# A change to a kernel

A Trainium2 kernel in Tile. Each change is traced through the code before it is run; then its result is given, and at the end why.

## The inputs

The reference program's inputs, by name, type and shape:

~~~text
x: float32 [16, 256, 512]
cond_2048: float32 [16, 512]
L0_cond_Wq: float32 [256, 256]
L0_cond_Wo: float32 [256, 256]
L2_cond_W_ih: float32 [512, 1536]
L2_cond_W_hh: float32 [512, 1536]
L2_cond_b_ih: float32 [1536]
L2_cond_b_hh: float32 [1536]
L3_cond_Wq: float32 [256, 256]
L3_cond_Wk: float32 [256, 256]
L3_cond_Wv: float32 [256, 256]
L3_cond_b: float32 [1]
~~~

## The kernel

This version passes the check below. Parts that the changes do not touch are left out, as marked.

~~~python
from contextlib import ExitStack
import numpy as np
import concourse.bass as bass
import concourse.tile as tile
from concourse import mybir
from concourse._compat import with_exitstack
F32 = mybir.dt.float32
U32 = mybir.dt.uint32
AF = mybir.ActivationFunctionType
ALU = mybir.AluOpType
AX = mybir.AxisListType
PSUM = bass.MemoryType.PSUM
P = 128
NEG = -1e30
B, D, T = 16, 256, 512
H0, DK0, R0 = 8, 32, 64
H3, DK3, R3 = 16, 16, 32
ROOM = 288
TAPS = 16
WIN = 32
PART = 16
EARLY = 4
def host_constants():
    cols, parts, at = {}, [], 0
    def put(name, a):
# ... lines 26 to 29 left out
        parts.append(full)
# ... lines 31 to 70 left out
    sections("3", H3, DK3, R3)
    selC = np.zeros((P, 2, P), np.float32)
    for gp in range(2):
        for r in range(P):
            if r % R3 < DK3:
                selC[r, gp, 64 * gp + DK3 * (r // R3) + r % R3] = 1.0
    put("selC", selC.reshape(P, 2 * P))
    slot, sub = np.arange(P) % R3, np.arange(P) // R3
    extra = [DK3, 0]
    for q in range(2):
        e, mine = extra[q], (slot // DK3 == q)
# ... lines 82 to 86 left out
    gsel = np.zeros((P, P), np.float32)
    for base in (0, 32, 64):
        for j in range(4):
            gsel[base + j, 32 * j : 32 * j + 32] = 1.0
            gsel[base + 4 + j, 32 * j : 32 * j + 32] = 1.0
    put("gsel", gsel)
    return np.concatenate(parts, axis=1), cols
# ... lines 94 to 124 left out
        self.engine, self.dur, self.prio, self.deps, self.takes, self.emit, self.mode, self.calls = engine, dur, prio, deps, takes, emit, mode, calls
        self.frees, self.users, self.end = [], [], None
class Plan:
# ... lines 128 to 133 left out
    def lay(self, places, base):
        self.places, self.base = iter(places), base
    def add(self, engine, dur, after, emit, mode=None, calls=1):
        prio = self.base + next(self.places)
# ... lines 138 to 141 left out
    def order(self):
# ... lines 143 to 147 left out
        at, out, mode = {}, [], None
# ... lines 149 to 152 left out
        def begin(n):
# ... lines 154 to 157 left out
            for res, _ in n.takes:
# ... lines 159 to 165 left out
        while ready:
            starts = [(t, n) for n in ready if (n.engine != "PE" or n is head) and (t := begin(n)) is not None]
            assert starts, "no instruction can go on"
            first = min(t for t, _ in starts)
# ... lines 170 to 174 left out
            for res in {r: 0 for r, _ in n.takes}:
                mine = [s for r, s in n.takes if r is res]
                for slot, i in zip(mine, res.pick(len(mine), t)):
# ... lines 178 to 181 left out
            if n.engine == "PE":
# ... lines 183 to 185 left out
                elif t > busy:
# ... lines 187 to 204 left out
def tile_kernel(ctx: ExitStack, tc: tile.TileContext, x, cond, Wq0, Wo0, W_ih, W_hh, b_ih, b_hh,
# ... lines 206 to 208 left out
    KC = D // P
    NT = T // P
    cpool = ctx.enter_context(tc.tile_pool(name="cpool", bufs=1))
    late, general = cols["late"], cols["general"]
    C = {0: cpool.tile([P, general], F32, tag="consts", name="C")}
    nc.sync.dma_start(out=C[0], in_=consts[:, 0:general])
    def cst(name):
        rows, at, n = cols[name]
        base = max(c for c in (0, general, late) if c <= at)
        return C[base][0:rows, at - base : at - base + n]
    ident = cst("ident")
    condT = cpool.tile([P, NT, B], F32, tag="condT", name="condT")
    posT = cpool.tile([P, NT, B], F32, tag="posT", name="posT")
    keysT = cpool.tile([P, B], F32, tag="keysT", name="keysT")
    tables = [nc.dram_tensor(f"table{b}", (ROOM, D), F32, kind="Internal").ap() for b in range(B)]
    togo = cpool.tile([P, NT, B], U32, tag="togo", name="togo")
    onem_dram = nc.dram_tensor("onem", (B, T), F32, kind="Internal").ap()
    flag = cpool.tile([1, 1], mybir.dt.int32, tag="flag", name="flag")
    xT = cpool.tile([P, NT, B, D], F32, tag="xT", name="xT")
    w3 = ctx.enter_context(tc.tile_pool(name="w3", bufs=1))
    upto_recurrence = ctx.enter_context(ExitStack())
    ypool = upto_recurrence.enter_context(tc.tile_pool(name="ypool", bufs=1))
    yw = [ypool.tile([P, NT, B, WIN], F32, tag=f"yw{i}", name=f"yw{i}") for i in range(2)]
    whh = cpool.tile([P, NT, 3 * T], F32, tag="whh", name="whh")
    gbias = cpool.tile([72, P], F32, tag="gbias", name="gbias")
    nbias = cpool.tile([P, NT], F32, tag="nbias", name="nbias")
    wih = cpool.tile([P, NT, 3 * T], F32, tag="wih", name="wih")
    sent_rows = {}
    def send(b, f):
        one = nc.gpsimd.indirect_dma_start(tables[b], bass.IndirectOffsetOnAxis(togo[:, f, b : b + 1], 0), xT[:, f, b], None,
                                           bounds_check=ROOM - 1, oob_is_err=False)
        others = sent_rows.setdefault(b, [])
        for other in others:
            tc.declare_no_dep(one.ins, other.ins, reason="rows of a table are sent to places that differ")
        others.append(one)
    def fetch_table(b, c0, tile_):
        if c0 == 0:
            got = nc.sync.dma_start(out=tile_[:, 0:2], in_=tables[b][0 : 2 * P].rearrange("(c p) d -> p c d", p=P))
        else:
            got = nc.sync.dma_start(out=tile_[0 : ROOM - 2 * P, 2], in_=tables[b][2 * P : ROOM])
        for one in sent_rows[b]:
            tc.add_manual_dep(got.ins, one.ins.name, mybir.DependencyInfo(mybir.DependencyClass.Sync, mybir.DependencyReason.DATA),
# ... lines 251 to 256 left out
    def load_square(pool, w, name, t=None):
        t = pool.tile([P, KC, D], F32, tag=name, name=name) if t is None else t
        nc.sync.dma_start(out=t, in_=w.rearrange("(oc p) c -> p oc c", p=P))
        return t
    def transposed(psm, wnat, oc, kc, name):
        ps = psm.tile([P, T], F32, tag="psm", name=name)
        nc.tensor.transpose(ps[:, 0:P], wnat[:, oc, kc * P : (kc + 1) * P], ident)
        return ps
    def projection(psm, wnat, flat, padded, R, dk, name):
        if padded is not None:
            nc.vector.memset(padded, 0.0)
        for oc in range(KC):
            for kc in range(KC):
                ps = transposed(psm, wnat, oc, kc, f"{name}t{oc}{kc}")
                if flat is not None:
                    nc.scalar.copy(flat[:, kc, oc * P : (oc + 1) * P], ps[:, 0:P])
                if padded is not None:
                    nh = P // dk
                    dst = padded[:, kc, oc * nh * R : (oc + 1) * nh * R].rearrange("p (h r) -> p h r", r=R)
                    nc.vector.tensor_copy(dst[:, :, 0:dk], ps[:, 0:P].rearrange("p (h i) -> p h i", i=dk))
    ENG = {mybir.EngineType.PE, mybir.EngineType.DVE, mybir.EngineType.Activation, mybir.EngineType.Pool}
    LEAD = 5
    class Attention:
        def __init__(self, es, n, H, dk, R, n_tiles, n_small, homes=None, e_homes=None):
# ... lines 281 to 284 left out
            self.work = es.enter_context(tc.tile_pool(name=f"work{n}", bufs=2))
            pS = es.enter_context(tc.tile_pool(name=f"pS{n}", bufs=1, space=PSUM))
            self.pS = [pS.tile([P, 2, T], F32, tag=f"pS{i}", name=f"pS{n}_{i}") for i in range(n_tiles)]
            self.at = 0
            self.pav = es.enter_context(tc.tile_pool(name=f"pav{n}", bufs=1, space=PSUM))
            self.psm = es.enter_context(tc.tile_pool(name=f"psm{n}", bufs=n_small, space=PSUM))
            hold = es.enter_context(tc.tile_pool(name=f"hold{n}", bufs=1))
# ... lines 292 to 295 left out
            for i in range(2):
                v = hold.tile([P, NT * H * R], F32, tag=f"v{i}", name=f"v{n}_{i}") if homes is None else homes[i]
# ... lines 298 to 301 left out
                m = hold.tile([P, NT * P], F32, tag=f"nm{i}", name=f"nm{n}_{i}") if homes is None else homes[2 + i]
# ... lines 303 to 305 left out
            self.qa, self.ka, self.e, self.acc, self.avs, self.rec = ({} for _ in range(6))
# ... lines 307 to 309 left out
        def small(self, name):
            return self.psm.tile([P, T], F32, tag="psm", name=f"{name}_{self.n}")
# ... lines 312 to 315 left out
        def mask_rows(self, b):
            rows = self.home_rows[0:2] if self.home_rows is not None else self.work.tile([2, T], F32, tag="rows", name=f"rows{self.n}_{b}", bufs=1)
# ... lines 318 to 320 left out
        def mask_k(self, b, rows, selK):
            ps = self.small(f"pmk_{b}")
            nc.tensor.matmul(ps, lhsT=selK, rhs=rows, start=True, stop=True)
            mk = self.home_mk if self.home_mk is not None else self.work.tile([P, T], F32, tag="mk", name=f"mk{self.n}_{b}", bufs=1)
            nc.scalar.activation(mk, ps, AF.Identity, bias=cst("row2" + self.n))
            return mk
        def values(self, b, half, xs, wT):
            v = self.V[b % 2]
            ps = self.small(f"pv_{b}_{half}").rearrange("p (c d) -> p c d", d=D)
# ... lines 330 to 334 left out
            for c in range(2):
                nc.scalar.copy(v[:, 2 * half + c, :, 0 : self.dk], ps[:, c].rearrange("p (h i) -> p h i", i=self.dk))
        def project(self, b, g, xs, w, name):
            ps = self.small(f"p{name}_{b}_{g}")
# ... lines 339 to 342 left out
        def q_tile(self, G):
            self.qa[G] = self.work.tile([P, T], F32, tag="qa", name=f"qa{self.n}_{G}", bufs=3)
            return self.qa[G]
        def k_tile(self, G):
            self.ka[G] = self.work.tile([P, T], F32, tag="ka", name=f"ka{self.n}_{G}", bufs=3)
            return self.ka[G]
        def for_max(self, n, jp):
            G, qc = divmod(n, NT)
# ... lines 351 to 356 left out
        def maximum(self, n, jp, ps):
            G, qc = divmod(n, NT)
            R, at = self.R, 2 * self.R * jp
            dst = self.NM[G % 2][:, qc, at : at + 2 * R].rearrange("p (j r) -> p j r", r=R)
            nc.vector.tensor_reduce(dst[:, :, self.dk + 1 : self.dk + 2].rearrange("p j r -> p (j r)"),
                                    ps, AX.X, ALU.max, negate=True)
        def subtract_max(self, G):
            pn = self.small(f"pn_{G}")
            for qc in range(NT):
                nc.tensor.transpose(pn[:, qc * P : (qc + 1) * P], self.NM[G % 2][:, qc, :], ident)
            nc.vector.tensor_tensor(self.qa[G], self.qa[G], pn, ALU.add)
        def for_exp(self, n, jp):
            G, kc = divmod(n, NT)
# ... lines 370 to 375 left out
        def exponential(self, n, jp, ps):
            if n not in self.e:
                self.e[n] = (self.e_homes[n % 3].rearrange("p (j t) -> p j t", t=T) if self.e_homes else
                             self.work.tile([P, self.J, T], F32, tag="e", name=f"e{self.n}_{n}", bufs=3))
            nc.scalar.activation(self.e[n][:, 2 * jp : 2 * jp + 2, :], ps, AF.Exp)
        def weigh(self, n):
            G, kc = divmod(n, NT)
            b, g = divmod(G, self.G)
            R = self.R
            if kc == 0:
                self.acc[G] = self.pav.tile([P, T], F32, tag="pav", name=f"pav{self.n}_{G}")
# ... lines 387 to 389 left out
            if kc == NT - 1:
                self.avs[G] = self.work.tile([P, T], F32, tag="avs", name=f"avs{self.n}_{G}", bufs=self.G + 3)
                nc.scalar.copy(self.avs[G], self.acc[G])
        def invert(self, b):
            ps = self.small(f"pack_{b}")
            pack = cst("pack" + self.n).rearrange("p (g c) -> p g c", c=32)
# ... lines 396 to 400 left out
            rec = self.work.tile([P, P], F32, tag="rec", name=f"rec{self.n}_{b}", bufs=1)
            nc.vector.reciprocal(rec, ps[:, 0:P])
            self.rec[b] = self.work.tile([P, 4, P], F32, tag="recs", name=f"recs{self.n}_{b}", bufs=1)
            nc.vector.tensor_tensor(self.rec[b], rec.unsqueeze(1).broadcast_to([P, 4, P]),
                                    cst("quarter").unsqueeze(2).broadcast_to([P, 4, P]), ALU.mult)
        def normalize(self, b, g):
            G = b * self.G + g
            ps = self.small(f"back_{G}")
            back = cst("back" + self.n).rearrange("p (g c) -> p g c", c=P)
            nc.tensor.matmul(ps, lhsT=back[:, g], rhs=self.rec[b].rearrange("p q c -> p (q c)"), start=True, stop=True)
            pbs = self.work.tile([P, T], F32, tag="pbs", name=f"pbs{self.n}_{G}", bufs=2)
            nc.scalar.copy(pbs, ps)
            nc.gpsimd.tensor_tensor(self.avs[G], self.avs[G], pbs, ALU.mult)
        def run(self):
            pairs = self.J // 2
            N = self.NG * NT
# ... lines 417 to 419 left out
            lo, hi = min(beats[0], -LEAD), max(beats[-1], N)
            def tasks(n, where):
                for f in self.tasks.pop((n, where), ()):
                    f()
            for n in range(lo, hi + 1):
# ... lines 425 to 438 left out
    def conv(f, k, t0):
        acc, lo = yw[t0 // WIN % 3][:, f], t0 - (TAPS - 1) + k
        nc.vector.scalar_tensor_tensor(acc, xT[:, f, :, lo : lo + WIN], condT[:, f, k : k + 1],
                                       xT[:, f, :, t0 : t0 + WIN] if k == 0 else acc, ALU.mult, ALU.add)
    def early_tiles(pool):
        xs = pool.tile([P, NT, TAPS - 1 + EARLY * PART], F32, tag="early", name="early")
        nc.gpsimd.memset(xs[:, :, 0 : TAPS - 1], 0.0)
        return xs, pool.tile([P, NT, PART, TAPS], F32, tag="products", name="products")
    def early(b, w, xs, products):
        if w == 0:
            yield "POOL", 0.7, lambda: nc.gpsimd.tensor_copy(xs[:, :, TAPS - 1 :], xT[:, :, b, 0 : EARLY * PART])
        a = xs[:, :, w * PART : w * PART + TAPS].unsqueeze(2).broadcast_to([P, NT, PART, TAPS])
# ... lines 451 to 453 left out
        y = yw[w // 2][:, :, b, w % 2 * PART : (w % 2 + 1) * PART]
        yield "DVE", 1.3, lambda: nc.vector.tensor_tensor(products, every, condT.unsqueeze(2).broadcast_to([P, NT, PART, TAPS]), ALU.mult)
        yield "DVE", 1.3, lambda: nc.vector.tensor_reduce(y, products, AX.X, ALU.add)
        yield "DVE", 0.2, lambda: nc.vector.tensor_tensor(y, y, xs[:, :, TAPS - 1 + w * PART : TAPS - 1 + (w + 1) * PART], ALU.add)
    w0 = upto_recurrence.enter_context(tc.tile_pool(name="w0", bufs=1))
    wqT = w0.tile([P, KC, D], F32, tag="wqT", name="wqT")
    woT = w0.tile([P, KC, D], F32, tag="woT", name="woT")
    with tc.tile_pool(name="setup0", bufs=1) as sp, tc.tile_pool(name="psetup0", bufs=2, space=PSUM) as pss:
# ... lines 462 to 466 left out
        projection(pss, load_square(sp, Wq0, "wq0nat"), wqT, None, R0, DK0, "wq0")
        projection(pss, load_square(sp, Wo0, "wo0nat"), woT, None, R0, DK0, "wo0")
# ... lines 469 to 482 left out
        ps = pss.tile([P, T], F32, tag="psm", name="pgood")
# ... lines 484 to 490 left out
        ps = pss.tile([P, T], F32, tag="psm", name="places")
        for f in range(NT):
            for f2 in range(f + 1):
                nc.tensor.matmul(ps[:, f * B : (f + 1) * B], lhsT=cst("upto" if f2 == f else "ones"),
                                 rhs=condT[:, f2, :], start=(f2 == 0), stop=(f2 == f))
        flat = posT.rearrange("p f b -> p (f b)")
        nc.vector.tensor_tensor(flat, ps[:, 0 : NT * B], condT.rearrange("p f b -> p (f b)"), ALU.mult)
        nc.vector.tensor_scalar(flat, flat, -1.0, None, ALU.add)
        for f in range(NT):
            nc.tensor.matmul(ps[:, NT * B : NT * B + B], lhsT=cst("ones"), rhs=condT[:, f, :],
                             start=(f == 0), stop=(f == NT - 1))
        nc.vector.tensor_copy(keysT, ps[:, NT * B : NT * B + B])
    nc.vector.memset(gbias, 0.0)
    GATE_R, GATE_Z, GATE_N = 0, 1, 2
    bi = b_ih.rearrange("(g f j i) -> g j f i", g=3, f=NT, i=32)
    bh = b_hh.rearrange("(g f j i) -> g j f i", g=3, f=NT, i=32)
    for at_row, src, g in ((0, bi, GATE_R), (4, bh, GATE_R), (36, bh, GATE_N), (64, bi, GATE_Z), (68, bh, GATE_Z)):
        nc.sync.dma_start(out=gbias[at_row : at_row + 4].rearrange("r (f i) -> r f i", i=32), in_=src[g])
    nc.sync.dma_start(out=nbias, in_=b_ih[2 * T : 3 * T].rearrange("(f p) -> p f", p=P))
    together = nc.values_load(flag[0:1, 0:1], min_val=0, max_val=1)
    def attend0_all():
        with ExitStack() as es:
            wp = es.enter_context(tc.tile_pool(name="w0", bufs=1))
            room2 = whh.rearrange("p a b -> p (a b)")
            homes2 = [room2[:, i * KC * T : (i + 1) * KC * T] for i in range(6)]
            C[general] = wp.tile([P, late - general], F32, tag="consts0", name="C0")
            nc.sync.dma_start(out=C[general], in_=consts[:, general:late])
            C[late] = wp.tile([P, 4], F32, tag="quarter", name="C0q")
            nc.sync.dma_start(out=C[late], in_=consts[:, late : late + 4])
            def load_x(b):
                xb = homes2[b % 3].rearrange("p (k t) -> p k t", t=T)
                nc.sync.dma_start(out=xb, in_=x[b].rearrange("(kc p) t -> p kc t", p=P))
                return xb
            G0 = H0 * R0 // P
            wqP = wp.tile([P, KC, H0 * R0], F32, tag="wqP", name="wqP")
# ... lines 526 to 530 left out
            with tc.tile_pool(name="setupG", bufs=1) as sp, tc.tile_pool(name="psetupG", bufs=2, space=PSUM) as pss:
# ... lines 532 to 536 left out
                for dc in range(KC):
                    flat = wonat[:, dc].rearrange("p h r -> p (h r)")
                    for g in range(G0):
                        ps = pss.tile([P, T], F32, tag="psm", name=f"wo0t{dc}{g}")
                        nc.tensor.transpose(ps[:, 0:P], flat[:, g * P : (g + 1) * P], ident)
                        nc.vector.tensor_copy(woP[:, g, dc * P : (dc + 1) * P], ps[:, 0:P])
            xs = {b: load_x(b) for b in range(3)}
            room, V0 = wih.rearrange("p a b -> p (a b)"), NT * H0 * R0
            homes = [room[:, i * V0 : (i + 1) * V0] for i in range(2)] + [room[:, 2 * V0 + i * T : 2 * V0 + (i + 1) * T] for i in range(4)]
            at = Attention(es, "0", H0, DK0, R0, 2, 3, homes, homes2[3:])
            tiles = early_tiles(wp)
            masks = {}
            def masks0(b):
                rows = at.mask_rows(b)
                mk = at.mask_k(b, rows, cst("selK0"))
                ps = at.small(f"pmq_{b}")
                nc.tensor.matmul(ps, lhsT=cst("selQ0"), rhs=rows, start=True, stop=True)
                mq = at.work.tile([P, T], F32, tag="mq", name=f"mq_{b}", bufs=1)
                nc.scalar.copy(mq, ps)
                masks[b] = (mk, mq)
            def project0(b, g):
                mk, mq = masks[b]
                ps = at.project(b, g, xs[b], wqP, "q")
                G = b * at.G + g
                nc.vector.scalar_tensor_tensor(at.q_tile(G), ps, cst("rows0"), mq, ALU.add, ALU.mult)
                nc.vector.scalar_tensor_tensor(at.k_tile(G), ps, cst("rows0"), mk, ALU.add, ALU.mult)
            def finish0(b, j):
                ps = at.small(f"po0_{b}_{j}")
# ... lines 565 to 570 left out
                nc.scalar.copy(xT[:, j, b], ps[:, 0:D])
                if j == NT - 1:
                    for w in range(EARLY if b < B - 1 else 1):
                        for _, _, f in early(b, w, *tiles):
# ... lines 575 to 593 left out
        load_rows(wih, W_ih)
        load_rows(whh, W_hh)
    def attend0_together():
        with ExitStack() as es:
            work = es.enter_context(tc.tile_pool(name="workA", bufs=1))
            pp = es.enter_context(tc.tile_pool(name="psumA", bufs=1, space=PSUM))
# ... lines 600 to 624 left out
            def tiles(name, n, shape, space=work):
                return plan.slots(n), [space.tile(shape, F32, tag=f"{name}{i}", name=f"{name}A{i}") for i in range(n)]
            J, R, NK, TAILK = 4, DK0, 3, ROOM - 2 * P
            GQ = H0 // J
            room, room2, taken = wih.rearrange("p a b -> p (a b)"), whh.rearrange("p a b -> p (a b)"), [0]
            def homes(n, *shape):
                size, lo = int(np.prod(shape)), taken[0]
                taken[0] += n * size
                made = [room2[:, lo + i * size : lo + (i + 1) * size] for i in range(n)]
# ... lines 634 to 662 left out
            ocs, OC = tiles("oc", 1, [P, NK, D])
# ... lines 664 to 668 left out
            def wide(to, left, right, start, stop):
                n = left.shape[1]
                for r in range(0, n, R):
                    nc.tensor.matmul(to[r : min(n, r + R)], lhsT=left[:, r : min(n, r + R)], rhs=right, start=start, stop=stop, skip_group_check=True)
# ... lines 673 to 680 left out
            def gather(b, g0):
# ... lines 682 to 688 left out
                for half in range(2):
# ... lines 690 to 697 left out
                    c = plan.add("ACT", 0.6, [m], lambda half=half, sm=sm: nc.scalar.copy(
# ... lines 699 to 715 left out
                for kc in range(KC):
# ... lines 717 to 722 left out
                    c = plan.add("ACT", 0.41, [m] + means, lambda kc=kc, sm=sm: nc.scalar.copy(XC[xc.i][:, kc, 0:ROOM], SM[:, sm.i][:, 0:ROOM]))
# ... lines 724 to 727 left out
                for g in range(GQ):
# ... lines 729 to 736 left out
                    c = plan.add("ACT", 0.4, [m], lambda sm=sm, k=k: nc.scalar.copy(K[k.i], SM[:, sm.i][:, 0 : ROOM + 1]))
                    d = plan.add("DVE", 0.29, [c], lambda k=k, kt=kt: nc.vector.tensor_tensor(
                        KT[kt.i].rearrange("p (j t) -> p j t", t=TAILK), K[k.i][:, 2 * P : ROOM].unsqueeze(1).broadcast_to([P, J, TAILK]),
                        cst("block4").unsqueeze(2).broadcast_to([P, J, TAILK]), ALU.mult))
# ... lines 741 to 744 left out
                for part in range(2):
                    sm = banks.new()
                    def turn(part=part, sm=sm):
                        for c in range(2) if part == 0 else [2]:
                            for g in range(GQ):
                                _, k, kt = heads[g][:3]
                                src = K[k.i][:, c * P : (c + 1) * P] if c < 2 else KT[kt.i]
                                nc.tensor.transpose(SM[:, sm.i][:, (c % 2) * D + g * P : (c % 2) * D + (g + 1) * P], src, ident)
# ... lines 753 to 755 left out
                    c = plan.add("ACT", 0.6 if part == 0 else 0.38, [m], lambda part=part, sm=sm: nc.scalar.copy(
# ... lines 757 to 760 left out
                n = plan.add("POOL", 0.7, [us.take(u)], lambda: nc.gpsimd.tensor_scalar(
                    U[u.i], cst("key"), keysT[:, b : b + 1], None, ALU.is_lt))
                return v, heads, v_done + [n], turned, u
            def group(g, b, gn, head, v, v_done, turned, cx, opened, u):
# ... lines 765 to 768 left out
                for qc in range(2):
                    st = [banks.new() for _ in range(J)]
# ... lines 771 to 776 left out
                    for jp in range(2):
                        def most(qc=qc, jp=jp, st=st):
                            for lo, some in together_in(st, jp):
                                nc.vector.tensor_reduce(NM[nm.i][:, qc, lo : lo + len(some)], SM[:, some[0] : some[-1] + 1, 0:ROOM], AX.X, ALU.max, negate=True)
# ... lines 781 to 801 left out
                scored, es, done = [], [], []
                for kc in (2, 0, 1):
                    home, e = (es_, e3s)[kc == 2], (es_, e3s)[kc == 2].new()
                    st = [banks.new() for _ in range(J)] if kc < 2 else [tail]
                    es.append((home, e))
                    def scores(kc=kc, st=st):
                        if kc == 2:
                            wide(SM[:, tail.i, 0:ROOM], cst("ones4"), NR[nr.i], False, True)
                            return
                        for own in (True, False):
                            for j in range(J):
                                r = slice(R * j, R * j + R)
                                nc.tensor.matmul(SM[:, st[j].i, 0:ROOM], lhsT=K[k.i][r, kc * P : (kc + 1) * P] if own else cst("ones")[r],
# ... lines 815 to 819 left out
                    for jp in range(2 if kc < 2 else 1):
                        def exponential(jp=jp, st=st, e=e, kc=kc):
# ... lines 822 to 824 left out
                            for lo, some in together_in(st, jp):
                                nc.scalar.activation(E[e.i][:, lo : lo + len(some)], SM[:, some[0] : some[-1] + 1, 0:ROOM], AF.Exp)
# ... lines 827 to 832 left out
                def weigh():
                    for kc in range(NK):
                        for to in (acc, total):
                            if kc == 2:
                                wide(SM[:, to.i, 0:ROOM], V[v.i][:, 2, g * P : (g + 1) * P] if to is acc else U[u.i][:, 2 * R :], E3[es[0][1].i], False, True)
                                continue
                            for j in range(J):
                                r = slice(R * j, R * j + R)
                                left = V[v.i][:, kc, g * P + r.start : g * P + r.stop] if to is acc else U[u.i][:, kc * R : (kc + 1) * R]
                                nc.tensor.matmul(SM[r, to.i, 0:ROOM], lhsT=left, rhs=E[es[kc + 1][1].i][:, j], start=(kc == 0), stop=False, skip_group_check=True)
                last = plan.add("PE", 2.88, done + v_done + [banks.take(acc), banks.take(total)], weigh, mode="c32")
                for home, e in es:
# ... lines 845 to 848 left out
                summed = plan.add("ACT", 0.41, [last, tots.take(tot)], lambda: nc.scalar.copy(TOT[tot.i], SM[:, total.i, 0:ROOM]))
                banks.free(total, summed)
                d = plan.add("DVE", 0.1, [k_done, opened], lambda: nc.vector.tensor_copy(CX[cx.i][:, g, ROOM:], K[k.i][:, ROOM:]))
                c = plan.add("ACT", 0.41, [last, d], lambda: nc.scalar.copy(CX[cx.i][:, g, 0:ROOM], SM[:, acc.i, 0:ROOM]))
# ... lines 853 to 892 left out
            def finish(b, g0, cx, done):
                plan.lay(PLACES["finish"], g0)
                oc, made, put, products = ocs.new(), [], [], []
                for part in range(2):
# ... lines 897 to 902 left out
                    m = plan.add("PE", 1.71 if part == 0 else 0.86, done + [banks.take(sm)] + ([] if part else [ocs.take(oc)]) + made, product, mode="c32")
                    products.append(m)
                    c = plan.add("ACT", 0.6 if part == 0 else 0.38, [m], lambda part=part, sm=sm: nc.scalar.copy(
                        OC[oc.i][:, 0:2].rearrange("p c d -> p (c d)") if part == 0 else OC[oc.i][0 : TAILK + 1, 2],
# ... lines 907 to 909 left out
                    put.append(plan.add("SP", 3.0, [c], lambda part=part: nc.sync.dma_start(
                        out=results[b][0 : 2 * P].rearrange("(c p) d -> p c d", p=P) if part == 0 else results[b][2 * P :],
                        in_=OC[oc.i][:, 0:2] if part == 0 else OC[oc.i][0 : TAILK + 1, 2])))
                cs.free(cx, *products)
                ocs.free(oc, *put)
# ... lines 915 to 928 left out
            def weights(g0, weighed, put):
                plan.lay(PLACES["weights"], g0)
                for t, w, after in ((wih, W_ih, weighed), (whh, W_hh, weighed + put)):
# ... lines 932 to 951 left out
        attend0_together()
    with cmp.Else():
        attend0_all()
    C[late] = w3.tile([P, consts.shape[1] - late], F32, tag="consts3", name="C3")
    nc.sync.dma_start(out=C[late], in_=consts[:, late:])
    wq3T = w3.tile([P, KC, D], F32, tag="wq3T", name="wq3T")
    wk3T = w3.tile([P, KC, D], F32, tag="wk3T", name="wk3T")
    wv3T = w3.tile([P, KC, D], F32, tag="wv3T", name="wv3T")
    b3_sb = w3.tile([P, 1], F32, tag="b3", name="b3_sb")
    nc.sync.dma_start(out=b3_sb, in_=b3.rearrange("(o n) -> o n", o=1).broadcast_to([P, 1]))
    top = w3.tile([P, 2], F32, tag="top", name="top")
    for q in range(2):
        nc.vector.scalar_tensor_tensor(top[:, q : q + 1], cst(f"oneC{q}"), b3_sb, cst(f"maxC{q}"), ALU.mult, ALU.add)
    with ExitStack() as es:
        gp = es.enter_context(tc.tile_pool(name="gru", bufs=2))
# ... lines 967 to 993 stand in the diff
                turned[p] = gp.tile([P, NT, PART, B], F32, tag="turned", name=f"turned_{p}")
            if kc == 0:
                turned["ps"] = psw.tile([P, T], F32, tag="psm", name=f"pt_{p}_{fo}")
            ps = turned["ps"][:, 0 : PART * B]
            for j in range(4):
                nc.tensor.matmul(ps[32 * j : 32 * j + 32], lhsT=wih[:, kc, 2 * T + fo * P + 32 * j : 2 * T + fo * P + 32 * j + 32],
                                 rhs=parts[p][:, kc].rearrange("p s b -> p (s b)"), start=(kc == 0), stop=(kc == NT - 1))
            if kc == NT - 1:
                nc.scalar.activation(turned[p][:, fo].rearrange("p s b -> p (s b)"), ps, AF.Identity, bias=nbias[:, fo : fo + 1])
        def state_part(slot, ps, g):
            for f in range(NT):
                for j in range(4):
                    nc.tensor.matmul(ps[32 * j : 32 * j + 32].rearrange("p (f i) -> p f i", i=32), lhsT=slot[:, f],
                                     rhs=gates(whh, f, j)[:, g], start=False, stop=(f == NT - 1), skip_group_check=True)
        def add_part(p, q):
            dst = xT[:, :, :, p * PART + q : (p + 1) * PART : 2]
# ... lines 1010 to 1018 stand in the diff
                return tl.rearrange("p (f r) -> p f r", r=2 * B)[:, :, B * (t % 2) : B * (t % 2) + B]
            def sbuf(name, shape):
                return gp.tile(shape, F32, tag=name, name=f"{name}_{t}")
            r, rT, hT, zT = (sbuf(n, [P, P]) for n in ("r", "rT", "hT", "zT"))
            rn, pre, nn, omz, d, m = (sbuf(n, [P, NT, B]) for n in ("rn", "pre", "nn", "omz", "d", "m"))
            state_part(slot, pr, GATE_R)
            nc.scalar.activation(r, pr, AF.Sigmoid)
            nc.vector.transpose(rT, r)
            state_part(slot, pn, GATE_N)
            nc.vector.transpose(hT, pn)
            nc.vector.tensor_tensor(rn, mine(hT), mine(rT), ALU.mult)
            nc.vector.tensor_tensor(pre, rn, turned[t // PART][:, :, t % PART], ALU.add)
            state_part(slot, pz, GATE_Z)
            nc.scalar.activation(nn, pre, AF.Tanh)
            halves = [slice(h * NT // 2, (h + 1) * NT // 2) for h in range(2)]
            for h in range(2):
                nc.vector.transpose(zT[:, h * P // 2 : (h + 1) * P // 2], pz[:, h * P // 2 : (h + 1) * P // 2])
            for f in halves:
                nc.scalar.activation(omz[:, f], mine(zT)[:, f], AF.Sigmoid, scale=-1.0)
            nc.vector.tensor_tensor(d, nn, before, ALU.subtract)
            for f in halves:
                nc.vector.tensor_tensor(m[:, f], d[:, f], omz[:, f], ALU.mult)
                nc.vector.tensor_tensor(after[:, f], m[:, f], before[:, f], ALU.add)
# ... lines 1042 to 1047 stand in the diff
        products = room[:, NT * n : NT * (n + PART * TAPS)].rearrange("p (f s k) -> p f s k", f=NT, k=TAPS)
        with tc.manual_schedule(engines=ENG):
            nc.scalar.activation(gp.tile([P, NT], F32, tag="table", name="table", bufs=1), nbias, AF.Sigmoid)
            nc.gpsimd.tensor_copy(xs[:, :, TAPS - 1 :], xT[:, :, B - 1, 0 : EARLY * PART])
            for w in range(1, EARLY):
                for _, _, f in early(B - 1, w, xs, products):
                    f()
            for t in hist:
# ... lines 1056 to 1070 stand in the diff
                take(1, f)
            for t in range(D):
# ... lines 1073 to 1096 stand in the diff
    def attend_all():
        with ExitStack() as es:
            hv = es.enter_context(tc.tile_pool(name="hv", bufs=1))
            homes = [hv.tile([P, NT * H3 * R3], F32, tag=f"hv{i}", name=f"hv{i}") for i in range(2)]
            homes += [wih[:, i, 0 : NT * P] for i in range(2)] + [wih[:, 0, NT * P : NT * P + T]]
            room = whh.rearrange("p a b -> p (a b)")
            at3 = Attention(es, "3", H3, DK3, R3, 3, 1, homes, [room[:, i * 4 * T : (i + 1) * 4 * T] for i in range(3)])
            xs3, mks = {}, {}
            wq3P = wih[:, 2, 0 : KC * H3 * R3].rearrange("p (c n) -> p c n", c=KC)
            wk3P = wih[:, 3, 0 : KC * H3 * R3].rearrange("p (c n) -> p c n", c=KC)
            selK3 = at3.work.tile([2, P], F32, tag="selK3", name="selK3", bufs=1)
            nc.vector.scalar_tensor_tensor(selK3, cst("selA3"), b3_sb[0:2], cst("selK3"), ALU.mult, ALU.add)
            for flat, padded in ((wq3T, wq3P), (wk3T, wk3P)):
                nc.vector.memset(padded, 0.0)
                for kc in range(KC):
                    nc.vector.tensor_copy(padded[:, kc].rearrange("p (h r) -> p h r", r=R3)[:, :, 0:DK3],
                                          flat[:, kc].rearrange("p (h i) -> p h i", i=DK3))
            def turn3(b, kc):
                if kc == 0:
                    xs3[b] = at3.work.tile([P, KC, T], F32, tag="x3", name=f"x3_{b}", bufs=3)
                ps = at3.small(f"px3_{b}_{kc}")
# ... lines 1118 to 1122 left out
            def query3(b, g):
                ps = at3.project(b, g, xs3[b], wq3P, "q")
                nc.scalar.activation(at3.q_tile(b * at3.G + g), ps, AF.Identity, bias=cst("row13"), scale=0.25)
            def key3(b, g):
                ps = at3.project(b, g, xs3[b], wk3P, "k")
                nc.vector.scalar_tensor_tensor(at3.k_tile(b * at3.G + g), ps, cst("rows3"), mks[b], ALU.add, ALU.mult)
            selC = cst("selC")
            def finish3(b, half):
                ps = at3.small(f"po3_{b}_{half}")
# ... lines 1132 to 1134 left out
                o = at3.work.tile([P, T], F32, tag="o", name=f"o_{b}_{half}")
                nc.vector.tensor_tensor(o, xs3[b][:, half, :], ps, ALU.add)
                nc.sync.dma_start(out=out[b, half * P : (half + 1) * P, :], in_=o)
            for b in range(B):
# ... lines 1139 to 1145 left out
                at3.put(o - 5, "end", lambda b=b: at3.values(b, 0, xs3[b], wv3T))
                at3.put(o - 1, "end", lambda b=b: at3.values(b, 1, xs3[b], wv3T))
# ... lines 1148 to 1154 left out
    def attend_together():
        with ExitStack() as es:
            work = es.enter_context(tc.tile_pool(name="workC", bufs=1))
            pp = es.enter_context(tc.tile_pool(name="psumC", bufs=1, space=PSUM))
# ... lines 1159 to 1176 left out
            def tiles(name, n, shape, space=work):
                return plan.slots(n), [space.tile(shape, F32, tag=f"{name}{i}", name=f"{name}C{i}") for i in range(n)]
            NK, G, TAILK = 3, H3 * R3 // P, ROOM - 2 * P
            room = whh.rearrange("p a b -> p (a b)")
            V = [room[:, i * NK * H3 * R3 : (i + 1) * NK * H3 * R3].rearrange("p (c h r) -> p c h r", c=NK, r=R3) for i in range(2)]
            V3 = [t[:, 2].rearrange("p (m q s) r -> p m q s r", m=2, q=2) for t in V]
            E = [wih.rearrange("p a b -> p (a b)")[:, i * 4 * T : (i + 1) * 4 * T].rearrange("p (j t) -> p j t", t=T) for i in range(3)]
# ... lines 1184 to 1188 left out
            ms, NM = tiles("nm", 2, [P, NT, R3])
            mts, MT = tiles("mt", 2, [P, NT, R3])
            as_, A = tiles("a", 7, [P, T])
            x3s, X3 = plan.slots(3), [room[:, 2 * NK * H3 * R3 + i * KC * T : 2 * NK * H3 * R3 + (i + 1) * KC * T].rearrange("p (k t) -> p k t", t=T) for i in range(3)]
# ... lines 1193 to 1206 left out
            def wide(to, left, right, start, stop):
                for j in range(P // R3):
                    nc.tensor.matmul(to[R3 * j : R3 * j + R3], lhsT=left[:, R3 * j : R3 * j + R3], rhs=right, start=start, stop=stop)
            for i in range(2):
                nc.gpsimd.memset(V[i], 0.0)
                for q, e in ((0, DK3), (1, 0)):
                    nc.gpsimd.memset(V[i][:, 0:2, q::2, e : e + 1], 1.0)
                    for j in range(4):
                        nc.gpsimd.memset(V3[i][R3 * j : R3 * j + R3, :, q, j, e : e + 1], 1.0)
                nc.gpsimd.memset(NM[i], 0.0)
                nc.gpsimd.memset(XS[i], 0.0)
            def gather(b, g0):
                plan.lay(PLACES["gather"], g0)
                ub, mk, t, xk, x3, v = us.new(), mks.new(), ts_.new(), xks.new(), x3s.new(), vs.new()
                n = plan.add("DVE", 0.4, [us.take(ub)], lambda: nc.vector.tensor_scalar(
                    UB[ub.i], cst("iota")[:, 0:ROOM], keysT[:, b : b + 1], NEG, ALU.is_ge, ALU.mult))
                for q in range(2):
                    n = plan.add("DVE", 0.4, [n] + ([mks.take(mk)] if q == 0 else []), lambda q=q: nc.vector.tensor_scalar(
                        MK[mk.i][:, q], UB[ub.i], cst(f"oneC{q}"), top[:, q : q + 1], ALU.mult, ALU.add))
# ... lines 1226 to 1233 left out
                for kc in range(KC):
# ... lines 1235 to 1239 left out
                    c = plan.add("ACT", 0.38, [m],
                                 lambda kc=kc, sm=sm: nc.scalar.copy(XK[xk.i][:, kc, 0 : 2 * P], SM[:, sm.i][:, 0 : 2 * P]))
                    c = plan.add("ACT", 0.3, [c],
                                 lambda kc=kc, sm=sm: nc.scalar.copy(
# ... lines 1244 to 1259 left out
                for c0 in range(0, NK, 2):
                    sm = banks.new()
                    some = range(c0, min(c0 + 2, NK))
                    def values(some=some, sm=sm, c0=c0):
                        for c in some:
                            for kc in range(KC):
                                wide(SM[:, sm.i][:, (c - c0) * D : (c - c0 + 1) * D],
                                     XK[xk.i][:, kc, c * P : c * P + P], wv3T[:, kc], kc == 0, kc == KC - 1)
                    m = plan.add("PE", 0.853 * len(some), moved + v_done + [banks.take(sm)] + ([] if c0 else [vs.take(v)]), values, mode="c32")
                    products.append(m)
                    for c in some:
                        def spread(c=c, sm=sm, c0=c0):
                            src = SM[:, sm.i][:, (c - c0) * D : (c - c0 + 1) * D]
                            if c < 2:
                                dst = V[v.i][:, c].rearrange("p (h q) r -> p h (q r)", q=2).rearrange("p h (m i) -> p h m i", i=DK3)
                                nc.scalar.copy(dst[:, :, 0::3], src.rearrange("p (h m i) -> p h m i", m=2, i=DK3))
                                return
                            src = src.rearrange("p (m s q i) -> p m s q i", m=2, q=2, i=DK3)
                            for j in range(4):
                                r = slice(R3 * j, R3 * j + R3)
                                dst = V3[v.i][r, :, :, j, 0:DK3]
                                steps = [list(d) for d in dst.ap]
                                steps[2][0] += DK3
                                nc.scalar.copy(bass.AP(tensor=dst.tensor, offset=dst.offset, ap=steps), src[r, :, j])
# ... lines 1284 to 1287 left out
            def heads(b, hp, g0, mk, xk, x3, moved, turned, made):
                plan.lay(PLACES["heads"], g0 + 2 * hp)
                done = [[], []]
                qt, kt = [qs.new() for _ in range(2)], [ks.new() for _ in range(2)]
                for w, x_, X_, deps, name, n, dur in ((wq3T, x3, X3, turned, "q", T, 1.706), (wk3T, xk, XK, moved + [made], "k", ROOM, 0.963)):
# ... lines 1293 to 1297 left out
                    for q in range(2):
                        if name == "q":
                            c = plan.add("ACT", 0.74, [m], lambda q=q, sm=sm: nc.scalar.activation(
                                Q[qt[q].i], SM[:, sm.i], AF.Identity, bias=cst(f"oneC{q}"), scale=cst(f"scaleC{q}")))
                        else:
                            c = plan.add("DVE", 0.5, [m], lambda q=q, sm=sm: nc.vector.scalar_tensor_tensor(
                                K[kt[q].i][:, 0:ROOM], SM[:, sm.i][:, 0:ROOM], cst(f"headC{q}"), MK[mk.i][:, q], ALU.mult, ALU.add))
# ... lines 1305 to 1307 left out
                for q in range(2):
                    def diagonal(q=q):
                        k = K[kt[q].i]
                        nc.vector.tensor_tensor(k[:, ROOM:].rearrange("p (j k) -> p j k", j=4),
                                                k[:, 2 * P : ROOM].unsqueeze(1).broadcast_to([P, 4, TAILK]),
                                                cst("quarter").unsqueeze(2).broadcast_to([P, 4, TAILK]), ALU.mult)
                    done[q].append(plan.add("DVE", 0.3, [done[q][-1]], diagonal))
                return qt, kt, done, m, last
            def group(g, b, gn, qt, kt, ready, v, v_done):
                plan.lay(PLACES["group"], gn)
                q, R, J = g % 2, R3, P // R3
                nm, mt, e_at = ms.new(), mts.new(), [DK3, 0][q]
                maxed, first = [], []
                for qc in range(NT):
                    st = [banks.new() for _ in range(J)]
# ... lines 1323 to 1328 left out
                    for jp in range(2):
                        def most(qc=qc, jp=jp, st=st):
                            for lo, some in together_in(st, jp):
                                nc.vector.tensor_reduce(NM[nm.i][:, qc, lo : lo + len(some)], SM[:, some[0] : some[-1] + 1, 0:ROOM], AX.X, ALU.max, negate=True)
# ... lines 1333 to 1346 left out
                for kc in range(NK):
                    home, e, st = (es_, e3s)[kc == 2], (es_, e3s)[kc == 2].new(), [banks.new() for _ in range(J if kc < 2 else 1)]
# ... lines 1349 to 1359 left out
                    for jp in range(2 if kc < 2 else 1):
                        def exponential(jp=jp, st=st, e=e, kc=kc):
# ... lines 1362 to 1364 left out
                            for lo, some in together_in(st, jp):
                                nc.scalar.activation(E[e.i][:, lo : lo + len(some)], SM[:, some[0] : some[-1] + 1], AF.Exp)
# ... lines 1367 to 1388 left out
                c = plan.add("ACT", 0.6, [last, as_.take(a)], lambda: nc.scalar.copy(A[a.i], SM[:, acc.i]))
                banks.free(acc, c)
                return a, c, last
            def finish(b, g0, a, done, x3):
# ... lines 1393 to 1396 left out
                for g in range(G):
                    e = [DK3, 0][g % 2]
                    out_.append(plan.add("SP", 2.2, [done[g]] + before, lambda g=g, e=e: nc.sync.dma_start(
                        out=direct.rearrange("(m j q) t -> m q j t", m=2, q=2)[g // 2, g % 2], in_=A[a[g].i][e::R3])))
# ... lines 1401 to 1472 left out
~~~

## The check

Each version is built for the chip and then run in the instruction-level simulator with its race detector on. The run must end, and the outputs must be finite and agree with the reference within bounds. A version can fail by a data race, a semaphore race, a deadlock, NaN or inf, wrong values, a read of memory that it has not written, or a refusal by the build. The simulator fills memory that was never written with NaN and refuses most reads of bytes that still belong to an earlier tile. Tile gives a tile its slot at its first write; tiles of one tag take their slots in the order in which the code first writes them, while other ready work may be reordered; a deadlock over slots is found when the kernel is built.

## Change 1, to the kernel above

~~~diff
--- before.py
+++ after.py
@@ -967,27 +967,30 @@
         gw = es.enter_context(tc.tile_pool(name="gruw", bufs=1))
         psg = es.enter_context(tc.tile_pool(name="psg", bufs=1, space=PSUM))
         psw = es.enter_context(tc.tile_pool(name="psw", bufs=2, space=PSUM))
+        pst = es.enter_context(tc.tile_pool(name="pst", bufs=1, space=PSUM))
         yw.append(gw.tile([P, NT, B, WIN], F32, tag="yw2", name="yw2"))
         hist = [gw.tile([P, PART, NT, 2 * B], F32, tag=f"hist{i}", name=f"hist{i}") for i in range(2)]
         def state(t):
             slot = hist[t // PART % 2][:, t % PART]
             at_col = B * ((t + 1) % 2)
             return slot[:, :, at_col : at_col + B], slot
-        sets = [[psg.tile([P, P], F32, tag=f"{n}{i}", name=f"p{n}{i}") for n in "rnz"] for i in range(2)]
-        bias = gw.tile([P, 3, P], F32, tag="bias", name="bias")
+        sets = [psg.tile([P, T], F32, tag=f"set{i}", name=f"set{i}") for i in range(2)]
+        bias = gw.tile([P, 3 * P], F32, tag="bias", name="bias")
         def gates(w, f, j):
             return w[:, f].rearrange("p (g c j i) -> p g j c i", g=3, c=NT, i=32)[:, :, j]
+        def bank(k, g):
+            return sets[k % 2][:, g * P : (g + 1) * P]
         def take(p, f):
             if f == 0:
                 parts[p] = gp.tile([P, NT, PART, B], F32, tag="xw", name=f"xw_{p}", bufs=3)
             lo = p % 2 * PART
-            nc.scalar.copy(parts[p][:, f], yw[p // 2 % 3][:, f, :, lo : lo + PART].rearrange("p b s -> p s b"))
-        def input_part(k, f, g):
+            (nc.scalar.copy if p < 2 else nc.gpsimd.tensor_copy)(parts[p][:, f], yw[p // 2 % 3][:, f, :, lo : lo + PART].rearrange("p b s -> p s b"))
+        def input_part(k, f):
             xw, s0 = parts[2 * k // PART], 2 * k % PART
             x2 = xw[:, f, s0 : s0 + 2].rearrange("p s b -> p (s b)")
             for j in range(4):
-                nc.tensor.matmul(sets[k % 2][0 if g == GATE_R else 2][32 * j : 32 * j + 32].rearrange("p (f i) -> p f i", i=32),
-                                 lhsT=x2, rhs=gates(wih, f, j)[:, g], start=False, stop=False, skip_group_check=True)
+                nc.tensor.matmul(sets[k % 2][32 * j : 32 * j + 32, 0 : 2 * P].rearrange("p (g f i) -> p g f i", g=2, i=32),
+                                 lhsT=x2, rhs=gates(wih, f, j)[:, 0:2], start=False, stop=False, skip_group_check=True)
         def turned_part(p, q):
             fo, kc = divmod(q, NT)
             if q == 0:
@@ -1010,9 +1013,9 @@
             at_col = B * ((q + 1) % 2)
             src = hist[p % 2][:, q::2, :, at_col : at_col + B].rearrange("p s f b -> p f b s")
             lo = p % 2 * PART
-            nc.vector.tensor_tensor(dst, yw[p // 2 % 3][:, :, :, lo + q : lo + PART : 2], src, ALU.add)
+            nc.gpsimd.tensor_tensor(dst, yw[p // 2 % 3][:, :, :, lo + q : lo + PART : 2], src, ALU.add)
         def step(t):
-            pr, pn, pz = sets[t // 2 % 2]
+            pr, pz, pn = (bank(t // 2, g) for g in (GATE_R, GATE_Z, GATE_N))
             before, slot = state(t - 1)
             after, _ = state(t)
             def mine(tl):
@@ -1042,6 +1045,8 @@
         wnats = [load_square(gw, w, n + "nat", t) for w, n, t in ((Wq3, "wq3", wqT), (Wk3, "wk3", woT), (Wv3, "wv3", None))]
         taps = [(f, k, w * WIN) for w in range(EARLY // 2, D // WIN) for f in range(NT) for k in range(TAPS)]
         parts, turned, added = {}, {}, 0
+        turns = [(wnat, flat, oc, kc, f"{name}t{oc}{kc}") for wnat, flat, name in zip(wnats, (wq3T, wk3T, wv3T), ("wq3", "wk3", "wv3"))
+                 for oc in range(KC) for kc in range(KC)]
         n = TAPS - 1 + EARLY * PART
         room = yw[2].rearrange("p f b s -> p (f b s)")
         xs = room[:, 0 : NT * n].rearrange("p (f s) -> p f s", f=NT)
@@ -1056,15 +1061,13 @@
                 nc.gpsimd.memset(t, 0.0)
             nc.vector.tensor_copy(hist[1][:, PART - 1, :, 0:B], condT)
             for k in range(2):
-                for ps, base in zip(sets[k], (0, 32, 64)):
-                    nc.tensor.matmul(ps, lhsT=cst("gsel")[base : base + 8], rhs=gbias[base : base + 8], start=True, stop=True)
-            for i, ps in enumerate(sets[0]):
-                nc.scalar.copy(bias[:, i], ps)
+                for g, base in ((GATE_R, 0), (GATE_N, 32), (GATE_Z, 64)):
+                    nc.tensor.matmul(bank(k, g), lhsT=cst("gsel")[base : base + 8], rhs=gbias[base : base + 8], start=True, stop=True)
+            nc.scalar.copy(bias, sets[0][:, 0 : 3 * P])
             for f in range(NT):
                 take(0, f)
-            xparts = [(f, g) for f in range(NT) for g in (GATE_R, GATE_Z)]
-            for f, g in xparts:
-                input_part(0, f, g)
+            for f in range(NT):
+                input_part(0, f)
             for q in range(PART):
                 turned_part(0, q)
             for f in range(NT):
@@ -1073,24 +1076,23 @@
                 step(t)
                 p, q = divmod(t, PART)
                 if t + 2 < D:
-                    for f, g in xparts[4 * (t % 2) : 4 * (t % 2) + 4]:
-                        input_part(t // 2 + 1, f, g)
+                    for f in range(2 * (t % 2), 2 * (t % 2) + 2):
+                        input_part(t // 2 + 1, f)
                     if t % 2:
-                        for i, ps in enumerate(sets[t // 2 % 2]):
-                            nc.scalar.copy(ps, bias[:, i])
+                        nc.scalar.copy(sets[t // 2 % 2][:, 0 : 3 * P], bias)
                 if p + 1 < D // PART:
                     turned_part(p + 1, q)
                 if p + 2 < D // PART and q >= 12:
                     take(p + 2, q - 12)
+                if added // 2 < p:
+                    add_part(*divmod(added, 2))
+                    added += 1
                 for _ in range(2):
-                    if added // 2 < p:
-                        add_part(*divmod(added, 2))
-                        added += 1
-                    elif taps:
+                    if taps:
                         conv(*taps.pop(0))
-                if t == 8:
-                    for wnat, flat, name in zip(wnats, (wq3T, wk3T, wv3T), ("wq3", "wk3", "wv3")):
-                        projection(psw, wnat, flat, None, R3, DK3, name)
+                if t >= 8 and t % 2 == 0 and turns:
+                    wnat, flat, oc, kc, name = turns.pop(0)
+                    nc.scalar.copy(flat[:, kc, oc * P : (oc + 1) * P], transposed(pst, wnat, oc, kc, name)[:, 0:P])
             for q in range(2):
                 add_part(D // PART - 1, q)
     upto_recurrence.close()
~~~

### Trace

1. Hunks in order.
   - Pools: `pst` (PSUM, bufs=1) is added. The six [P, P] PSUM tiles become two [P, T] tiles `set0`/`set1`. `bias` becomes [P, 3*P], and `bank(k, g)` slices columns g*P..(g+1)*P.
   - `take`: for p >= 2 the copy moves from ACT to GpSimd.
   - `input_part`: the r and z matmuls merge into one of 256 columns.
   - `add_part`: DVE becomes GpSimd.
   - `step`: `pr, pz, pn` come from `bank`.
   - `turns`: a list of 12 transposes is added.
   - Setup: three `start=True` bias matmuls now go into one tile per k, followed by one copy to `bias`. `xparts` is gone.
   - Main loop: merged `input_part` calls and one refill copy; at most one `add_part` per step, then two `conv` per step; one transpose per even step from t = 8.

2. PSUM space. Before, `psg` held six tiles padded to a bank, plus two in `psw`: 8 banks. After: 2 + 2 + 1 = 5. [P, T] in fp32 is 512*4 = 2048 bytes, one bank. `bias` stays at 1536 bytes per partition. No space question is left.

3. Merged matmul shapes. `gates(wih, f, j)` is [P, g=3, c=4, i=32], and `[:, 0:2]` takes g = 0, 1, which are `GATE_R, GATE_Z`. The output is columns 0:256 seen as (g f i) with g=2 and i=32, so f=4. Sizes match, 256 <= 512. Output partitions 32j..32j+32 are unchanged. `bank` with g = 0, 1, 2 puts r, z, n at 0, 128 and 256, and `pr, pz, pn` follow the same names. This closes.

4. Engines. `nc.gpsimd.tensor_copy(parts[p][:, f], yw[...])` has both operands in SBUF (pools `gru`, `ypool`/`gruw`). `nc.gpsimd.tensor_tensor(dst, yw..., src, ALU.add)` uses `xT`, `yw` and `hist`, all SBUF. The Trainium skill bars GpSimd from PSUM. Legal.

5. Does sharing a bank disturb the written-bits? Setup issues R, then N, then Z, each `start=True`, into one bank on all four quadrants. The PSUM page of the Trainium skill says such a matmul clears the bits of the whole 2 KiB bank but not the data. After Z only columns 128..255 have bits set. `nc.scalar.copy(bias, sets[0][:, 0 : 3 * P])` still reads right data. Then `input_part(0, 0)` with `start=False` overwrites columns 0..127 where the bit is clear, so the r bias is lost. `state_part(slot, pn, GATE_N)` at t=0, f=0 likewise overwrites the n bias.

6. How far does step 5 reach? Both sets lose R and N bias in their first use: set 0 at t=0,1 and set 1 at t=2,3. Afterwards the matmuls have set the bits in all 384 columns, and `nc.scalar.copy(sets[t // 2 % 2][:, 0 : 3 * P], bias)` does not change them, so later use accumulates onto the bias. The fault is finite: gates of four steps without their r bias and hidden n bias. Its size depends on `b_ih` and `b_hh`, whose values are not printed. Wrong, but of unknown weight against the bounds.

7. Engines on one bank. The ACT sigmoid of `pr` and the PE write of `pn` now meet in one bank. Tile orders same-bank accesses of two engines within a tensor, so this costs time and causes no conflict.

8. Transposes. `turns` has 3*2*2 = 12 entries, popped at t = 8, 10, ..., 30. Each allocates one `psm` tile in `pst` and copies it out at once, so the next waits on that copy, which is already issued. The flats `wq3T, wk3T, wv3T` are all written by t=30, before attention. Closes.

9. The rate of `conv` and `add_part`. `taps` runs w = 2..7, 4*16 = 64 entries each. Old loop: two slots per step shared, `if added // 2 < p: add_part ... elif taps: conv`. New loop: one `add_part` when due, then always two `conv`. By the start of step t, 2t taps have been popped, up to 384 at t=192. Window w therefore begins at t = 32(w-2).

10. Does a faster `conv` read `xT` positions already replaced? Window w reads from 32w-15, in part 2w-1; `add_part(2w-1, ...)` runs at t = 32w. The window is finished at 32(w-1). No.

11. Is `yw` filled in time for `take`? Part 2w is taken from t = 16(2w-2)+12 = 32(w-1)+12, after window w ends. Yes. `yw[2]` also hosts `xs` and `products`, but those uses are written earlier in the code than the first `conv`.

12. Is a `yw` buffer reused before its last reader? `conv` writes `yw[t0 // WIN % 3][:, f]`; window 3 (t0=96) goes to `yw[0]`. `add_part(p, q)` reads `yw[p // 2 % 3]`; parts 0 and 1 also use `yw[0]`.
    - t=16: p=1, added=0, `add_part(0,0)`. t=17: added=1, 0<1, `add_part(0,1)`. added=2; from t=18 to 31, 1<1 is false.
    - t=32: p=2, 2//2=1<2, so `add_part(1,0)`, added=3. Then two `conv`. Popped so far: 64, so the next entries are (0, 0, 96) and (0, 1, 96).
    - `conv(0, 0, 96)` writes `acc = yw[0][:, 0]`, all 16 batches and all 32 positions.
    - t=33: 3//2=1<2, `add_part(1,1)` reads `yw[0][:, :, :, 17:32:2]`.

13. So at t=33 the f=0 plane of that read holds taps 0 and 1 of window 96..127 instead of y at 17, 19, ..., 31. Both sit in program order, and Tile's tracked dependencies preserve exactly that order: the conv write precedes the `add_part` read. Thus no race and no NaN, only the wrong finite data in `xT[:, 0, :, 17:32:2]`. `take(1, f)` ran in setup, so the recurrence itself had its right input; only the residual sum is spoilt.

14. Against the old loop: at t=32 both slots did `add_part(1,0)` and `add_part(1,1)`, and conv had been delayed at t=16, so nothing was overwritten. In the new loop the same happens for w=4 at t=64 (part 3, `yw[1]`), w=5 at t=96, w=6 at t=128 and w=7 at t=160. Each time 8 odd positions of 128 features are replaced for all batches: 40 positions of 256. `xT` feeds the final attention and its residual, so these are errors of order one.

15. Weighing. Step 12 is certain on every schedule and large; step 5 comes earlier in time but its size depends on bias values. Both give finite wrong values. Nothing points to a build refusal, deadlock or race. The forecast is wrong values, with the `yw` overwrite between `add_part(1,0)` and `add_part(1,1)` deciding.

Verdict before the run: it gives wrong values (chance of passing: 3 in 100).

### Result

The version failed with a data race.

~~~text
PsumBankConflict: PSUM bank conflict (core 0): PE WRITE(set0_9725) and the earlier PE WRITE(set0_9725) both use PSUM bank 0, partitions 0-31, and nothing orders them: the earlier instruction is PE instruction #2716 and engine PE is only synchronized with PE instructions through #2715. PSUM collision: two Tensor Engine matmuls from different row tiles (stationary operands at SBUF partitions 0 and 32, tiling mode 32x128) write the same PSUM bank quadrant (partitions 0-127 and 0-127) without ordering. The PE array runs different row tiles of one tiling mode concurrently; on trn2 this is NRT error 1004 (PSUM_COLLISION) at 4 or more fp32 columns per matmul and silently wrong sums at 1-2 columns.
Prior Instruction I-9749 :  PE Matmult wait:S[Activation_49]>=552 out=[dt.float32@set0_9725_set:[[512, 128], [1, 128]]] in=[dt.float32@gbias_75_set:[[128, 8], [1, 128]], dt.float32@C3_9697_set+1297:[[1425, 8], [1, 128]]] start_tensor_calc=True stop_tensor_calc=True tile_size=(32, 128) tile_position=(0, 0) 
Current Instruction I-9750 :  PE Matmult out=[dt.float32@set0_9725_set+256:[[512, 128], [1, 128]]] in=[dt.float32@gbias_75_set+4096:[[128, 8], [1, 128]], dt.float32@C3_9697_set+46897:[[1425, 8], [1, 128]]] start_tensor_calc=True stop_tensor_calc=True tile_size=(32, 128) tile_position=(32, 0) 
~~~

## Trying a fix

The message sets I-9749 against I-9750: PE writes of `set0` from gbias partitions 0 and 32 into one bank, unordered. `bank(k, g)` put the three gates into one [P, T] tile, while the bias matmuls still take operands at bases 0, 32, 64, hence three row tiles. Offset 256 is the N slice. Queue order does not separate row tiles; three tiles did before. `set1` has the same slip. A repair must also cure step 5's lost bits and step 12's overwrite: one 72-row matmul over 384 columns cures the collision and the bits together. Its gate-separated operand fits behind `products`, ending at column 1724 of `room`'s 2048. Starting the taps one step later puts each window after `add_part(., 1)`.

~~~diff
--- before.py
+++ after.py
@@ -1061,7 +1061,11 @@
                 nc.gpsimd.memset(t, 0.0)
             nc.vector.tensor_copy(hist[1][:, PART - 1, :, 0:B], condT)
+            lo = NT * (n + PART * TAPS)
+            apart = room[0:72, lo : lo + 3 * P]
+            nc.vector.memset(apart, 0.0)
+            for g, base in ((GATE_R, 0), (GATE_N, 32), (GATE_Z, 64)):
+                nc.vector.tensor_copy(apart[base : base + 8, g * P : (g + 1) * P], gbias[base : base + 8])
             for k in range(2):
-                for g, base in ((GATE_R, 0), (GATE_N, 32), (GATE_Z, 64)):
-                    nc.tensor.matmul(bank(k, g), lhsT=cst("gsel")[base : base + 8], rhs=gbias[base : base + 8], start=True, stop=True)
+                nc.tensor.matmul(sets[k][:, 0 : 3 * P], lhsT=cst("gsel")[0:72], rhs=apart, start=True, stop=True)
             nc.scalar.copy(bias, sets[0][:, 0 : 3 * P])
             for f in range(NT):
@@ -1089,5 +1093,5 @@
                     added += 1
                 for _ in range(2):
-                    if taps:
+                    if taps and t > 0:
                         conv(*taps.pop(0))
                 if t >= 8 and t % 2 == 0 and turns:
~~~

One matmul per set leaves no second row tile and sets the bits of all 384 columns. Zero blocks keep the gates apart. Window w now starts at t = 32(w-2)+1, where `add_part` precedes `conv`, and ends at 32(w-1), before its `take` at 32(w-1)+12; all 384 taps end at t=192. No SBUF is added. The remaining risk is a hidden conflict in the shared bank or in the moves to GpSimd. A pass is likely. Chance of passing: 83 in 100.

The patched version passed the check.

The run confirms that both hunks together pass; neither was tested alone, and the patched version was not run on a chip. The patch cures the collision: one matmul per set has no second row tile to meet. By the code it also removes the lost bits and the `yw` overwrite. It drops no tap: the whole queue of taps runs one step later. It adds one memset and three copies in the setup.

## Why change 1 failed

The rule is in the message and on the PSUM page of the Trainium skill: different row tiles of one tiling mode may not write the same quadrant of one PSUM bank at the same time, and software must order them. Before the change the gates of `sets[k]` were separate tiles, each padded to its own bank; that protected these lines.

The fault is one of the chip too: at 4 or more fp32 columns the message names error 1004, as the page does, and each of these matmuls writes 128. That was not run on a chip.

The trace in hindsight. Step 5 quoted the very matmuls, "R, then N, then Z, each `start=True`, into one bank", but never asked which array rows each uses. `[base : base + 8]` shows three row tiles. Step 7 considered only PE against ACT and ended with "causes no conflict"; PE against PE was not visited. Step 15's "Nothing points to" a race falls with it, and so does its forecast: the setup matmuls ended the run before the `yw` overwrite could decide anything.

Step 5's lost bias is sound by the PSUM page, and step 6 counts rightly the four steps whose gates lose it; the state also carries the error into later steps.

The second fault, steps 12 to 14, recounts correctly, but the failing run stopped earlier, so its effect was never seen. In the patched version `if taps and t > 0` holds the whole queue of taps back by one step, so at t=33 `add_part(1,1)` reads `yw[0]` before `conv(0, 0, 96)` writes it. Step 14's "order one" is unproved.

To carry over. When PSUM tiles are merged into one bank, list the start partition and row count of the stationary operand of every matmul that writes it: writes to the same quadrant of that bank from different row tiles of one tiling mode need an order or separate banks. Check also whether a later `start=True` clears the written-bits of an earlier group there.
